# A change to a kernel

A Trainium2 kernel in raw Bass. Each change is traced through the code before it is run; then its result is given, and at the end why.

## The inputs

The reference program's inputs, by name, type and shape:

~~~text
L0_attn_x: float32 [1, 4096, 256]
L0_attn_in_ln_w: float32 [256]
L0_attn_in_ln_b: float32 [256]
L0_attn_q_ln_w: float32 [256]
L0_attn_q_ln_b: float32 [256]
L0_attn_k_ln_w: float32 [256]
L0_attn_k_ln_b: float32 [256]
L0_attn_out_ln_w: float32 [256]
L0_attn_out_ln_b: float32 [256]
L0_attn_W_in: float32 [256, 1024]
L0_attn_W_out: float32 [512, 256]
L0_attn_Wq: float32 [256, 512]
L0_attn_bq: float32 [512]
L0_attn_Wk: float32 [256, 512]
L0_attn_bk: float32 [512]
L0_attn_smear_factor: float32 [16]
L0_attn_log_scale: float32 [16]
L0_ffn_wqkv: float32 [2, 256, 1536]
L0_ffn_q_scale: float32 [2, 64]
L0_ffn_k_scale: float32 [2, 64]
L0_ffn_wo: float32 [2, 512, 256]
L0_ffn_ln_g: float32 [2, 256]
L0_ffn_ln_b: float32 [2, 256]
L0_ffn_w1: float32 [2, 256, 1364]
L0_ffn_b1: float32 [2, 1364]
L0_ffn_w2: float32 [2, 682, 256]
L0_ffn_b2: float32 [2, 256]
~~~

## The kernel

This version passes the check below. Parts that the changes do not touch are left out, as marked.

~~~python
from contextlib import ExitStack
import numpy as np
import concourse.bass as bass
from concourse import mybir
F32 = mybir.dt.float32
F32R = mybir.dt.float32r
ALU = mybir.AluOpType
ACT = mybir.ActivationFunctionType
AX_X = mybir.AxisListType.X
P = 128
D = 256
DC = D // P
TOKENS = 4096
NW = TOKENS // P
LAYERS = 2
NORM_ROWS = 10 * DC
UNITS = LAYERS * NW
EPS = 1e-5
MH, MD = 16, 32
ME = MH * MD
MG = ME // P
MR = P // MD
MV = MD + 1
H, HD = 8, 64
E = H * HD
HP = H // 2
QK_SCALE = 8.0
HID = int(D * 4 * 2 / 3)
HC = -(-HID // P)
HIDP = HC * P
TAIL = HID - (HC - 1) * P
ROWS = NORM_ROWS + LAYERS * 2 * HC
MASKED = -1e30
STEP_HEADS = {"a0": (0, 2), "a1": (1, 3), "b0": (4, 6), "b1": (5, 7)}
# ... lines 35 to 54 left out
    before = np.where(i >= j, f(0), f(MASKED)).astype(f)
# ... lines 56 to 62 left out
    at, n = {}, 0
    for name, a in parts.items():
        at[name] = (n, n + a.shape[1])
# ... lines 66 to 78 left out
    def __init__(self, k, c, low):
        self.k, self.c, self.low = k, c, low
        self.parity = c % 2
    def number(self):
        return 2 * self.k + self.c
    def back(self, d):
        return Unit(self.k, self.c - d, self.low - d)
    def exists(self):
        return self.low >= 0
    def turn(self):
        return self.k + self.c // 2
class Steps:
    def __init__(self, sem, names):
        self.sem, self.names, self.next = sem, names.split(), 0
    def done(self, name):
        assert self.names[self.next] == name, (self.names[self.next], name)
        self.next = (self.next + 1) % len(self.names)
        return self.sem
    def at(self, name, unit):
        return len(self.names) * unit.number() + self.names.index(name) + 1
def build(nc, x_d, in_w, in_b, q_w, q_b, k_w, k_b, out_w, out_b, W_in, W_out, Wq, bq, Wk, bk,
          smear, log_scale, wqkv, q_scale, k_scale, wo, ln_g, ln_b, w1, b1, w2, b2,
          table_d, rot_d, table_at, out_d):
    TW = table_d.shape[1]
    x2_d = nc.dram_tensor("x2_between_layers", [TOKENS, D], F32, kind="Internal").ap()
    s_d = nc.dram_tensor("s_between_passes", [TOKENS, D], F32, kind="Internal").ap()
    x_f = x_d.rearrange("a t d -> (a t) d")
    out_f = out_d.rearrange("a t d -> (a t) d")
    with ExitStack() as ctx:
        def sb(name, shape):
            return ctx.enter_context(nc.sbuf_tensor(name, shape, F32))
        def sb_halves(name, shape):
            with nc.sbuf_tensor(name + "_in", shape, F32) as loaded:
                pass
            return sb(name, shape), loaded
        def sem(name):
            return ctx.enter_context(nc.semaphore(name))
        table = sb("table", [P, TW])
        def tab(name):
            a, b = table_at[name]
            return table[:, a:b]
# ... lines 120 to 166 left out
        v_mix = sb("v_mix", [P, MH, MV])
# ... lines 168 to 172 left out
        k_dec = sb("k_dec", [P, ME])
# ... lines 174 to 193 left out
        kT = sb("kT", [P, 2, HP, 2, P])
# ... lines 195 to 218 left out
        bank = [ctx.enter_context(nc.psum_tensor(f"bank{i}", [P, 512], F32)) for i in range(8)]
        mix_bank = bank[0:2]
        proj_bank = bank[2]
        att_bank = bank[3:6]
        mlp_bank = bank[6:8]
        mix_pe = Steps(sem("mix_pe"), "xt q k v p qt kt kb s0 s1 s2 s3 o0 o1 st0 st1 gt wout")
        mix_act = Steps(sem("mix_act"), "xt exp tanh halo kt qt gt")
        mix_dve = Steps(sem("mix_dve"), "xl q k max p sum kscale kinv qeps v ksmear kdec "
                        "s0 s1 s2 s3 den0 rec0 o0 go0 den1 rec1 o1 go1 st0 st1 "
                        "ystat yaggr yvar")
# ... lines 229 to 233 left out
        proj_act = Steps(sem("proj_act"), "halo xt q k square v qt kt")
        proj_dve = Steps(sem("proj_dve"), "xl sqsum clip cos rot knorm ql kl")
        proj_pool = Steps(sem("proj_pool"), "table other inv")
        att_pe = Steps(sem("att_pe"), "sa0 sa1 sb0 sb1 ta0 ta1 pva tb0 tb1 pvb wo")
        att_act = Steps(sem("att_act"), "ea0 ea1 eb0 ta0 ta1 eb1 pva tb0 tb1 pvb")
# ... lines 239 to 241 left out
        mlp_pe = Steps(sem("mlp_pe"), "ht g0 a0 ga w2")
        mlp_act = Steps(sem("mlp_act"), "ht g0 ga")
        mlp_dve = Steps(sem("mlp_dve"), "stat aggr var hn a0 ga x2")
# ... lines 245 to 267 left out
        setup_dve = Steps(sem("setup_dve"), "cols spread bias rneg rcopy smear1 smear2 keep eps half mix_l "
                          "qkv_0 b1_0 w1_0 wo_0 qkv_1 wo_1 b1_1 w1_1")
        setup_pool = sem("setup_pool")
        SMALL_DMAS = 18 + 13
        MIX_W_DMAS = 4
        PADS = 3
        W1_DMAS = 2
        W2_DMAS = 2
        QKV_CUT = {0: 0, NW: 1}
        WO_CUT = {1: 0, NW + 1: 1}
        W1_FOLD = {1: 0, NW + 2: 1}
        POOL_SETUP = 5
        ONCE = Unit(0, 0, 0)
        block = ctx.enter_context(nc.Block())
        row = lambda u: bass.ds(u.number() * P, P)
        window = lambda u: u if u.low < NW else u.back(NW)
        layer = lambda u: 0 if u.low < NW else 1
        def halved(ap):
            return ap.bitcast(F32R)
# ... lines 287 to 299 left out
        def turn_bank(u, a):
            return proj_bank if u.low < NW else mix_bank[a]
        def norm_cols(n):
            return cols[:, n * DC:(n + 1) * DC]
        def streams(i):
            return (i if i.low < NW else None,
                    i if i.low < UNITS else None,
                    i.back(1) if 1 <= i.low < UNITS + 1 else None,
                    i.back(2) if 2 <= i.low < UNITS + 2 else None,
                    i.back(3) if i.low >= NW + 3 else None)
# ... lines 310 to 329 left out
            def everywhere(v):
                return v.unsqueeze(0).to_broadcast([P, v.shape[0]])
# ... lines 332 to 344 left out
            def load_wqkv(l):
                sp.dma_start(wqkv_in[:, 1, :, :], wqkv[l].rearrange("(c p) n -> p c n", p=P)).then_inc(wqkv_loaded, 16)
            def load_wo(l):
                sp.dma_start(wo_in[:, 1, :, :], wo[l].rearrange("(c p) n -> p c n", p=P)).then_inc(wo_loaded, 16)
            def load_w1(l):
                w1_v = w1[l].rearrange("(c p) (a n) -> p c a n", p=P, a=2)
                w1_t = w1_s[:, :, :].rearrange("p c (a n) -> p c a n", a=2)
                for a in range(2):
                    sp.dma_start(w1_t[:, :, a, 0:HID], w1_v[:, :, a, :]).then_inc(w1_loaded, 16)
            def load_w2(l):
                sp.dma_start(w2_s[:, 0:HC - 1, :],
                             w2[l][0:(HC - 1) * P, :].rearrange("(m p) n -> p m n", p=P)).then_inc(w2_loaded, 16)
                sp.dma_start(w2_s[0:TAIL, HC - 1, :], w2[l][(HC - 1) * P:HID, :]).then_inc(w2_loaded, 16)
            def load_b2(l):
                sp.dma_start(b2_s[:, :], everywhere(b2[l])).then_inc(b2_loaded, 16)
# ... lines 360 to 416 left out
                    sp.wait_ge(mlp_pe.sem, mlp_pe.at("ga", mlp_u))
# ... lines 418 to 453 left out
            def root(out, in_, w):
                return pool.tensor_tensor(out, in_, half_neg[:, 0:w], ALU.pow)
# ... lines 456 to 502 left out
                    pool.wait_ge(mix_act.sem, mix_act.at("kt", n))
# ... lines 504 to 540 left out
            def norm1(n):
                pool.wait_ge(norm_dve.sem, norm_dve.at("var", n))
                root(small_x[:, 1:2], small_x[:, 0:1], 1).then_inc(norm_pool.done("rstd"), 1)
            def norm2(n):
                pool.wait_ge(norm_dve.sem, norm_dve.at("var2", n))
                root(small_x[:, 3:4], small_x[:, 2:3], 1).then_inc(norm_pool.done("rstd2"), 1)
# ... lines 547 to 549 left out
            def copy(out, in_):
                return act.activation(out, in_, ACT.Copy)
# ... lines 552 to 562 left out
            def cut_qkv(l):
                act.wait_ge(wqkv_loaded, 16 * (l + 1))
                copy(halved(wqkv_s[:, 0, :, :]), wqkv_in[:, 1, :, :]).then_inc(setup_act.done(f"qkv_{l}"), 1)
            def cut_wo(l):
                act.wait_ge(wo_loaded, 16 * (l + 1))
                copy(halved(wo_s[:, 0, :, :]), wo_in[:, 1, :, :]).then_inc(setup_act.done(f"wo_{l}"), 1)
            def exps(step, a):
                s = list(STEP_HEADS).index(step)
                act.wait_ge(att_dve.sem, att_dve.at("m" + step, a))
                for j, h in enumerate(STEP_HEADS[step]):
                    c = 2 * s + j
                    ins = act.activation(prob[:, h, :], prob[:, h, :], ACT.Exp, bias=neg_max[:, c:c + 1],
                                         scale=QK_SCALE, accum_out=row_sum[:, c:c + 1])
                ins.then_inc(att_act.done("e" + step), 1)
            def turned(step, half, a, b):
                act.wait_ge(att_pe.sem, att_pe.at("t" + step, a))
                copy(pT[:, half, :, :], b[:, :].rearrange("p (b i) -> p b i", b=4))\
                    .then_inc(att_act.done("t" + step), 1)
# ... lines 581 to 610 left out
                    exps("b0", a)
# ... lines 612 to 615 left out
                    act.wait_ge(mlp_pe.sem, mlp_pe.at("ht", m))
# ... lines 617 to 628 left out
                    exps("b1", a)
# ... lines 630 to 638 left out
                    act.wait_ge(mlp_pe.sem, mlp_pe.at("g0", m))
# ... lines 640 to 648 left out
                    act.wait_ge(mix_pe.sem, mix_pe.at("kt", mix))
# ... lines 650 to 666 left out
                    act.wait_ge(mlp_pe.sem, mlp_pe.at("ga", m))
# ... lines 668 to 685 left out
                    act.wait_ge(proj_pe.sem, proj_pe.at("kt", proj))
# ... lines 687 to 697 left out
        def _(dve):
# ... lines 699 to 706 left out
            def pace():
                dve.memset(paced[:, :], 0.0)
            def norm1(n):
                p = n.parity
                dve.wait_ge(x_loaded[p], 16 * (n.turn() + 1))
                dve.bn_stats(stats_x[:, :], x_s[:, p, :]).then_inc(norm_dve.done("stat"), 1)
                dve.wait_ge(norm_dve.sem, norm_dve.at("stat", n))
                pace()
                dve.bn_aggr(mv_x[:, :], stats_x[:, :]).then_inc(norm_dve.done("aggr"), 1)
                dve.wait_ge(norm_dve.sem, norm_dve.at("aggr", n))
                dve.tensor_scalar(small_x[:, 0:1], mv_x[:, 1:2], EPS, None, ALU.add)\
                   .then_inc(norm_dve.done("var"), 1)
            def norm2(n):
                p = n.parity
                dve.wait_ge(norm_pool.sem, norm_pool.at("rstd", n))
                if n.back(2).exists():
                    dve.wait_ge(att_dve.sem, att_dve.at("x1", n.back(2)))
                dve.tensor_scalar(xn[:, p, :], x_s[:, p, :], mv_x[:, 0:1], small_x[:, 1:2],
                                  ALU.subtract, ALU.mult).then_inc(norm_dve.done("xn"), 1)
                dve.tensor_scalar(small_x[:, 2:3], mv_x[:, 1:2], small_x[:, 1:2], small_x[:, 1:2],
                                  ALU.mult, ALU.mult).then_inc(norm_dve.done("sq"), 1)
                dve.wait_ge(norm_dve.sem, norm_dve.at("sq", n))
                dve.tensor_scalar(small_x[:, 2:3], small_x[:, 2:3], EPS, None, ALU.add)\
                   .then_inc(norm_dve.done("var2"), 1)
            def norm3(n):
                p = n.parity
                dve.wait_ge(norm_pool.sem, norm_pool.at("rstd2", n))
                if n.back(1).exists():
                    dve.wait_ge(mix_pe.sem, mix_pe.at("xt", n.back(1)))
                dve.tensor_scalar(xh[:, :], xn[:, p, :], small_x[:, 3:4], None, ALU.mult)\
                   .then_inc(norm_dve.done("xh"), 1)
# ... lines 738 to 752 left out
            def weigh(step, a):
                s = list(STEP_HEADS).index(step)
                dve.wait_ge(att_act.sem, att_act.at("e" + step, a))
                dve.reciprocal(row_inv[:, 2 * s:2 * s + 2], row_sum[:, 2 * s:2 * s + 2])\
                   .then_inc(att_dve.done("r" + step), 1)
                dve.wait_ge(att_dve.sem, att_dve.at("r" + step, a))
                for j, h in enumerate(STEP_HEADS[step]):
                    c = 2 * s + j
                    ins = dve.tensor_scalar(prob[:, h, :], prob[:, h, :], row_inv[:, c:c + 1], None, ALU.mult)
                ins.then_inc(att_dve.done("n" + step), 1)
            def heads(ap):
                return ap.rearrange("p (h d) -> p h d", d=MD)
# ... lines 765 to 781 left out
            def state_add(mix, g):
                k = str(g // 2)
                b = mix_bank[g // 2][:, 0:2 * MR * MV].rearrange("p (g c) -> p g c", g=2)
                dve.wait_ge(mix_pe.sem, mix_pe.at("st" + k, mix))
                dve.wait_ge(mix_pool.sem, mix_pool.at("sdec", mix))
                for r in range(MR):
                    rows, cols = slice(r * MD, (r + 1) * MD), slice(r * MV, (r + 1) * MV)
                    ins = dve.tensor_tensor(state[rows, g:g + 2, cols], b[rows, :, cols],
                                            state[rows, g:g + 2, cols], ALU.add)
                ins.then_inc(mix_dve.done("st" + k), 1)
            def decay_scores(mix, r):
                b = mix_bank[r % 2][:, :].rearrange("p (g i) -> p g i", g=MG)
                dve.wait_ge(mix_pe.sem, mix_pe.at(f"s{r}", mix))
                dve.tensor_tensor(att[:, r, 0:MG // 2, :], b[:, 0:MG // 2, :], decay[:, r, :, :], ALU.mult)
                dve.tensor_tensor(att[:, r, MG // 2:MG, :], b[:, MG // 2:MG, :],
                                  causal.unsqueeze(1).to_broadcast([P, MG // 2, P]), ALU.mult)\
                   .then_inc(mix_dve.done(f"s{r}"), 1)
            def hidden_tail(m):
                bias = b1_s[layer(m)]
                dve.wait_ge(mlp_act.sem, mlp_act.at("ga", m))
                for j in range(4, HC):
                    ins = dve.scalar_tensor_tensor(hid[:, j, :], mlp_bank[0][:, (j - 2) * P:(j - 1) * P],
                                                   bias[:, j:j + 1], gel[:, j, :], ALU.add, ALU.mult)
                ins.then_inc(mlp_dve.done("ga"), 1)
            def first_norm():
                norm1(Unit(0, 0, 0))
                norm2(Unit(0, 0, 0))
                norm3(Unit(0, 0, 0))
# ... lines 810 to 837 left out
            def low(w, w_in, c, scale):
                return dve.scalar_tensor_tensor(halved(w[:, 1, c, :]), w_in[:, 1, c, :], norm_cols(scale)[:, c:c + 1],
                                                w[:, 0, c, :], ALU.mult, ALU.subtract)
# ... lines 841 to 845 left out
            def cut_qkv(l):
                dve.wait_ge(setup_act.sem, setup_act.at(f"qkv_{l}", ONCE))
                dve.tensor_tensor(halved(wqkv_s[:, 1, :, :]), wqkv_in[:, 1, :, :], wqkv_s[:, 0, :, :], ALU.subtract)\
                   .then_inc(setup_dve.done(f"qkv_{l}"), 1)
            def cut_wo(l):
                dve.wait_ge(setup_act.sem, setup_act.at(f"wo_{l}", ONCE))
                dve.tensor_tensor(halved(wo_s[:, 1, :, :]), wo_in[:, 1, :, :], wo_s[:, 0, :, :], ALU.subtract)\
                   .then_inc(setup_dve.done(f"wo_{l}"), 1)
            def low_out(a, first, name, steps):
                dve.wait_ge(att_act.sem, att_act.at(name, a))
                dve.tensor_tensor(halved(oT[:, 1, first:first + 2, :]),
                                  att_bank[0][:, 0:2 * P].rearrange("p (b i) -> p b i", b=2),
                                  oT[:, 0, first:first + 2, :], ALU.subtract).then_inc(att_dve.done(steps), 1)
            def low_turned(u, name, done, halves, b):
                dve.wait_ge(proj_act.sem, proj_act.at(name, u))
                dve.tensor_tensor(halved(halves[:, 1]), b[:, :].rearrange("p (g i) -> p g i", g=HP), halves[:, 0],
                                  ALU.subtract).then_inc(proj_dve.done(done), 1)
            def low_x(xt, b):
                return dve.tensor_tensor(halved(xt[:, 1, :, :]), b[:, 0:D].rearrange("p (c t) -> p c t", c=DC),
                                         xt[:, 0, :, :], ALU.subtract)
            def fold(l):
                at = NORM_ROWS + l * 2 * HC
                dve.wait_ge(setup_pe.sem, setup_pe.at(f"b1_{l}", ONCE))
                dve.tensor_tensor(b1_s[l][:, :], proj_bank[:, 0:2 * HC], cols[:, at:at + 2 * HC], ALU.add)\
                   .then_inc(setup_dve.done(f"b1_{l}"), 1)
                for c in range(DC):
                    ins = dve.tensor_scalar(w1_s[:, c, :], w1_s[:, c, :], norm_cols(6 + 2 * l)[:, c:c + 1],
                                            None, ALU.mult)
                ins.then_inc(setup_dve.done(f"w1_{l}"), 1)
            def body(i):
# ... lines 876 to 894 left out
                if m is not None:
# ... lines 896 to 902 left out
                    dve.tensor_scalar(small_h[:, 0:1], mv_h[:, 1:2], EPS, None, ALU.add)\
                       .then_inc(mlp_dve.done("var"), 1)
                if a is not None:
                    scores("a1", a, att_bank[1])
                if m is not None:
# ... lines 908 to 910 left out
                    dve.tensor_scalar(h_n[:, P:D], x1_shift[:, m.parity, :], mv_h[:, 0:1], small_h[:, 1:2],
                                      ALU.subtract, ALU.mult).then_inc(mlp_dve.done("hn"), 1)
                if a is not None:
                    scores("b0", a, att_bank[2])
                    weigh("a0", a)
                if mix is not None:
                    dve.wait_ge(mix_pe.sem, mix_pe.at("q", mix))
                    dve.tensor_tensor(qk[:, 0:ME], mix_bank[0][:, :], bias_mix[:, 2, :], ALU.add)\
                       .then_inc(mix_dve.done("q"), 1)
# ... lines 920 to 937 left out
                if mix is not None:
                    dve.wait_ge(mix_pe.sem, mix_pe.at("k", mix))
                    dve.tensor_tensor(qk[:, ME:2 * ME], mix_bank[1][:, :], bias_mix[:, 3, :], ALU.add)\
                       .then_inc(mix_dve.done("k"), 1)
                    dve.wait_ge(mix_dve.sem, mix_dve.at("k", mix))
                    dve.tensor_reduce(qk_max[:, :], heads(qk), AX_X, ALU.max).then_inc(mix_dve.done("max"), 1)
                if u is not None:
                    dve.wait_ge(proj_act.sem, proj_act.at("square", u))
                    dve.tensor_reduce(sq_sum[:, :], rot[:, :].rearrange("p (h d) -> p h d", d=HD), AX_X, ALU.add)\
                       .then_inc(proj_dve.done("sqsum"), 1)
                    dve.wait_ge(proj_dve.sem, proj_dve.at("sqsum", u))
                    dve.tensor_scalar(sq_clip[:, :], sq_sum[:, :], 1e-24, None, ALU.max)\
                       .then_inc(proj_dve.done("clip"), 1)
                if a is not None:
                    scores("b1", a, att_bank[2])
                if mix is not None:
                    dve.wait_ge(mix_pe.sem, mix_pe.at("p", mix))
                    dve.tensor_tensor(p_lin, mix_bank[1][:, :], bias_mix[:, 1, :], ALU.add)\
                       .then_inc(mix_dve.done("p"), 1)
                if mix is not None:
                    dve.wait_ge(mix_act.sem, mix_act.at("exp", mix))
                    dve.tensor_reduce(qk_sum[:, :], heads(qk), AX_X, ALU.add).then_inc(mix_dve.done("sum"), 1)
                    dve.wait_ge(mix_dve.sem, mix_dve.at("sum", mix))
                    dve.tensor_tensor(k_norm[:, :], qk_sum[:, MH:2 * MH], head_scale[:, :], ALU.mult)\
# ... lines 962 to 966 left out
                if mix is not None:
                    dve.wait_ge(mix_pe.sem, mix_pe.at("v", mix))
                    dve.tensor_tensor(v_mix[:, :, 0:MD], heads(mix_bank[0][:, :]), heads(bias_mix[:, 0, :]),
                                      ALU.add).then_inc(mix_dve.done("v"), 1)
                if a is not None:
                    weigh("b1", a)
                if u is not None:
                    four = lambda ap: ap.rearrange("p (a h d) -> p a h d", a=2, h=H)
                    dve.wait_ge(proj_pool.sem, proj_pool.at("table", u))
                    dve.tensor_tensor(four(rot[:, :]), four(raw[:, :]),
                                      rot_t[:, 0:2, :, :].rearrange("p a s f -> p a (s f)").unsqueeze(2)
                                      .to_broadcast([P, 2, H, HD]), ALU.mult).then_inc(proj_dve.done("cos"), 1)
                    dve.wait_ge(proj_pool.sem, proj_pool.at("other", u))
                    dve.wait_ge(proj_dve.sem, proj_dve.at("cos", u))
                    dve.tensor_tensor(rot[:, :], rot[:, :], rot_other[:, :], ALU.add)\
                       .then_inc(proj_dve.done("rot"), 1)
                if i.low in WO_CUT:
                    cut_wo(WO_CUT[i.low])
                if a is not None:
                    low_out(a, 0, "pva", "la")
                if mix is not None:
                    dve.wait_ge(mix_pool.sem, mix_pool.at("kkeep", mix))
                    for g in range(MG):
                        ins = dve.scalar_tensor_tensor(kT_mix[:, g, :], kT_raw[:, g, 0:P], smear_s[:, g:g + 1],
                                                       kT_mix[:, g, :], ALU.mult, ALU.add)
                    ins.then_inc(mix_dve.done("ksmear"), 1)
                if u is not None:
                    k_h = rot[:, E:2 * E].rearrange("p (h d) -> p h d", d=HD)
                    dve.wait_ge(proj_pool.sem, proj_pool.at("inv", u))
                    dve.wait_ge(proj_dve.sem, proj_dve.at("rot", u))
                    dve.tensor_tensor(k_h, k_h, inv_norm[:, u.parity, H:2 * H].unsqueeze(2).to_broadcast([P, H, HD]),
                                      ALU.mult).then_inc(proj_dve.done("knorm"), 1)
                if m is not None:
                    bias = b1_s[layer(m)]
                    dve.wait_ge(mlp_pe.sem, mlp_pe.at("a0", m))
                    dve.wait_ge(mlp_act.sem, mlp_act.at("g0", m))
                    for j in range(4):
                        ins = dve.scalar_tensor_tensor(hid[:, j, :], mlp_bank[1][:, j * P:(j + 1) * P],
                                                       bias[:, j:j + 1], gel[:, j, :], ALU.add, ALU.mult)
                    ins.then_inc(mlp_dve.done("a0"), 1)
                if m is not None and mix is None:
                    hidden_tail(m)
                if mix is not None:
                    dve.wait_ge(mix_pe.sem, mix_pe.at("kb", mix))
                    dve.tensor_tensor(heads(k_dec[:, :]), heads(mix_bank[1][:, :]),
                                      key_decay.unsqueeze(2).to_broadcast([P, MH, MD]), ALU.mult)\
                       .then_inc(mix_dve.done("kdec"), 1)
                if mix is not None:
                    decay_scores(mix, 0)
                if u is not None:
                    low_turned(u, "qt", "ql", qT, turn_bank(u, 0))
                if mix is not None:
                    decay_scores(mix, 1)
                if a is not None:
                    low_out(a, 2, "pvb", "lb")
                if mix is not None:
                    dve.wait_ge(mix_pool.sem, mix_pool.at("gate", mix))
                    for r in range(2, MR):
                        decay_scores(mix, r)
                if u is not None:
                    low_turned(u, "kt", "kl", kT[:, :, :, u.parity, :], turn_bank(u, 1))
                if m is not None and mix is not None:
                    hidden_tail(m)
                if nxt is not None:
                    norm1(nxt)
                if a is not None:
                    dve.wait_ge(att_pe.sem, att_pe.at("wo", a))
                    if layer(a) == 0:
                        res = xn
                    else:
                        res = x_res
                        dve.wait_ge(res_loaded[a.parity], 16 * (window(a).turn() + 1))
                    dve.tensor_tensor(x1[:, a.parity, :], att_bank[1][:, 0:D], res[:, a.parity, :], ALU.add)\
                       .then_inc(att_dve.done("x1"), 1)
# ... lines 1041 to 1043 left out
                    norm2(nxt)
                if mix is not None:
                    mix_read(mix, 2)
                if mix is not None:
                    state_add(mix, 0)
                if nxt is not None:
                    norm3(nxt)
                if mix is not None:
                    state_add(mix, 2)
                if m is not None:
                    dve.wait_ge(mlp_pe.sem, mlp_pe.at("w2", m))
                    dve.wait_ge(att_pool.sem, att_pool.at("x1b", m))
                    if layer(m) == 1:
                        dve.wait_ge(x2_stored, 16 * NW)
                    elif m.back(1).exists():
                        dve.wait_ge(x2_stored, 16 * m.number())
                    dve.tensor_tensor(x2[:, :], mlp_bank[1][:, 0:D], x1b[:, m.parity, :], ALU.add)\
                       .then_inc(mlp_dve.done("x2"), 1)
                if mix is not None:
                    b = mix_bank[1][:, 0:D]
                    dve.wait_ge(mix_pe.sem, mix_pe.at("wout", mix))
                    dve.bn_stats(stats_y[:, :], b).then_inc(mix_dve.done("ystat"), 1)
                    dve.wait_ge(mix_dve.sem, mix_dve.at("ystat", mix))
# ... lines 1067 to 1073 left out
        def _(pe):
            def mm(out, lhsT, rhs, first, last):
                return pe.matmul(out, lhsT, rhs, start=first, stop=last)
            def mm3(out, left, right, first, last):
                for n, (a, b) in enumerate(((1, 0), (0, 1), (0, 0))):
                    ins = pe.matmul(out, halved(left[:, a]), halved(right[:, b]), start=first and n == 0,
                                    stop=last and n == 2)
                return ins
            def transposes(out, parts):
                for j, part in enumerate(parts):
                    ins = pe.transpose(out[:, j * P:(j + 1) * P], part, ident)
                return ins
# ... lines 1086 to 1088 left out
            pe.transpose(bank[4][:, 0:ROWS], rows_in, ident[0:ROWS, 0:ROWS]).then_inc(setup_pe.done("cols"), 1)
            pe.wait_ge(setup_dve.sem, setup_dve.at("spread", ONCE))
            pe.wait_ge(mix_w_loaded, 16 * MIX_W_DMAS)
            for t in range(2):
                for c in range(DC):
                    ins = mm(bank[t][:, :], spread[:, 0, c, :], win_in[:, 1, c, t * ME:(t + 1) * ME], c == 0, c == DC - 1)
            ins.then_inc(setup_pe.done("vp"), 1)
            for n, (w, name) in enumerate(((wq_in, "q"), (wk_in, "k"))):
                for c in range(DC):
                    ins = mm(bank[2 + n][:, :], spread[:, 1 + n, c, :], w[:, 1, c, :], c == 0, c == DC - 1)
                ins.then_inc(setup_pe.done(name), 1)
            pe.wait_ge(setup_dve.sem, setup_dve.at("mix_l", ONCE))
            pe.wait_ge(setup_pool, POOL_SETUP)
            def fold(i, l):
                pe.wait_ge(w1_loaded, 16 * W1_DMAS * (l + 1))
                pe.wait_ge(proj_act.sem, proj_act.at("kt", i.back(1)))
                for j in range(2 * HC):
                    for c in range(DC):
                        ins = mm(proj_bank[:, j:j + 1], w1_s[:, c, j * P:(j + 1) * P],
                                 norm_cols(7 + 2 * l)[:, c:c + 1], c == 0, c == DC - 1)
                ins.then_inc(setup_pe.done(f"b1_{l}"), 1)
                pe.wait_ge(setup_dve.sem, setup_dve.at(f"b1_{l}", ONCE))
            def att_scores(step, a, b):
                for j, h in enumerate(STEP_HEADS[step]):
                    rows = slice(HD * (h % 2), HD * (h % 2) + HD)
                    ins = mm3(b[:, j * 2 * P:(j + 1) * 2 * P], qT[rows, :, h // 2, :],
                              kT[rows, :, h // 2, :, :].rearrange("p t s j -> p t (s j)"), True, True)
                ins.then_inc(att_pe.done("s" + step), 1)
            def att_turn(step, a, b):
                pe.wait_ge(att_dve.sem, att_dve.at("n" + step, a))
                parts = [prob[:, h, s * P:(s + 1) * P] for h in STEP_HEADS[step] for s in range(2)]
                transposes(b, parts).then_inc(att_pe.done("t" + step), 1)
            def att_values(half, a, b):
                for s in range(2):
                    for j, h in enumerate(STEP_HEADS[f"{half}{s}"]):
                        out = b[HD * (h % 2):HD * (h % 2) + HD, j * P:(j + 1) * P]
                        for slot in range(2):
                            ins = mm(out, v_loc[:, slot, h * HD:(h + 1) * HD], pT[:, s, 2 * j + slot, :],
                                     slot == 0, slot == 1)
                ins.then_inc(att_pe.done("pv" + half), 1)
            def mix_linear(mix, step, b, w, col):
                for c in range(DC):
                    ins = mm3(b[:, :], xhT[:, :, c, :], w[:, :, c, col:col + ME], c == 0, c == DC - 1)
                ins.then_inc(mix_pe.done(step), 1)
            def proj_linear(u, step, col):
                for c in range(DC):
                    ins = mm3(proj_bank[:, :], xT[:, :, c, 1 - c:1 - c + P], wqkv_s[:, :, c, col:col + E],
                              c == 0, c == DC - 1)
                ins.then_inc(proj_pe.done(step), 1)
            def hidden(m, b, at, first, count):
                for j in range(count):
                    for c in range(DC):
                        ins = mm(b[:, (at + j) * P:(at + j + 1) * P], w1_s[:, c, (first + j) * P:(first + j + 1) * P],
                                 hT_n[:, c, :], c == 0, c == DC - 1)
                return ins
            def out_projection(a):
                if window(a).low == 0:
                    pe.wait_ge(setup_dve.sem, setup_dve.at(f"wo_{layer(a)}", ONCE))
                pe.wait_ge(att_dve.sem, att_dve.at("lb", a))
                for g in range(HP):
                    ins = mm3(att_bank[1][:, 0:D], oT[:, :, g, :], wo_s[:, :, g, :], g == 0, g == HP - 1)
                ins.then_inc(att_pe.done("wo"), 1)
            def turn_q(u):
                if u.low < NW:
                    pe.wait_ge(proj_act.sem, proj_act.at("v", u))
                if u.low == NW:
                    pe.wait_ge(y_dve.sem, y_dve.at("yn", u.back(1)))
                pe.wait_ge(proj_dve.sem, proj_dve.at("rot", u))
                transposes(turn_bank(u, 0), [rot[:, g * P:(g + 1) * P] for g in range(HP)])\
                    .then_inc(proj_pe.done("qt"), 1)
            def turn_k(u):
                if u.low < NW:
                    pe.wait_ge(proj_dve.sem, proj_dve.at("ql", u))
                pe.wait_ge(proj_dve.sem, proj_dve.at("knorm", u))
                transposes(turn_bank(u, 1), [rot[:, E + g * P:E + (g + 1) * P] for g in range(HP)])\
                    .then_inc(proj_pe.done("kt"), 1)
            def mlp_out(m, first, last):
                if first == 0:
                    if window(m).low == 0:
                        pe.wait_ge(w2_loaded, 16 * W2_DMAS * (layer(m) + 1))
                    pe.wait_ge(mlp_dve.sem, mlp_dve.at("a0", m))
                if last > 4:
                    pe.wait_ge(mlp_dve.sem, mlp_dve.at("ga", m))
                for j in range(first, last):
                    ins = mm(mlp_bank[1][:, 0:D], hid[:, j, :], w2_s[:, j, :], j == 0, j == HC - 1)
                if last == HC:
                    ins.then_inc(mlp_pe.done("w2"), 1)
            def mix_scores(mix, r):
                steps, name = [(mix_act, "kt"), (mix_dve, "kdec"), (mix_dve, "s0"), (mix_dve, "s1")][r]
                pe.wait_ge(steps.sem, steps.at(name, mix))
                rows = slice(r * MD, (r + 1) * MD)
                for g in range(MG):
                    ins = mm(mix_bank[r % 2][:, g * P:(g + 1) * P], kT_mix[rows, g, :], qT_mix[rows, g, :],
                             True, True)
                ins.then_inc(mix_pe.done(f"s{r}"), 1)
            def mix_out(mix, k):
                for g in (2 * k, 2 * k + 1):
                    q_g = qT_dec[:, g, :] if g < MG // 2 else qT_mix[:, g, :]
                    at = (g % 2) * MR * MV
                    mm(mix_bank[k][:, at:at + MR * MV], q_g, state[:, g, :], True, False)
                    for r in range(MR):
                        ins = mm(mix_bank[k][:, at + r * MV:at + (r + 1) * MV], att[:, r, g, :],
                                 v_mix[:, g * MR + r, :], False, r == MR - 1)
                ins.then_inc(mix_pe.done(f"o{k}"), 1)
            def body(i):
                mix, u, a, m, f = streams(i)
                if i.low in W1_FOLD:
                    fold(i, W1_FOLD[i.low])
                if u is not None:
                    if layer(u) == 0:
                        pe.wait_ge(norm_dve.sem, norm_dve.at("xn", u))
                        src = xn
                    else:
                        pe.wait_ge(x_loaded[u.parity], 16 * (u.turn() + 1))
                        src = x_s
                    if u.back(1).exists():
                        if u.low <= NW:
                            pe.wait_ge(proj_dve.sem, proj_dve.at("kl", u.back(1)))
                        else:
                            pe.wait_ge(proj_act.sem, proj_act.at("v", u.back(1)))
                    transposes(proj_bank, [src[:, u.parity, c * P:(c + 1) * P] for c in range(DC)])\
                        .then_inc(proj_pe.done("xt"), 1)
                if mix is not None:
                    pe.wait_ge(norm_dve.sem, norm_dve.at("xh", mix))
                    if mix.back(1).exists():
                        pe.wait_ge(mix_act.sem, mix_act.at("gt", mix.back(1)))
                    transposes(mix_bank[0], [xh[:, c * P:(c + 1) * P] for c in range(DC)])\
                        .then_inc(mix_pe.done("xt"), 1)
                if a is not None:
                    pe.wait_ge(proj_dve.sem, proj_dve.at("kl", a))
                    if a.back(1).exists():
                        pe.wait_ge(att_dve.sem, att_dve.at("lb", a.back(1)))
                    att_scores("a0", a, att_bank[0])
                if a is not None:
                    if a.back(1).exists():
                        pe.wait_ge(att_dve.sem, att_dve.at("x1", a.back(1)))
                    att_scores("a1", a, att_bank[1])
                if u is not None:
                    if window(u).low == 0:
                        pe.wait_ge(setup_dve.sem, setup_dve.at(f"qkv_{layer(u)}", ONCE))
                    pe.wait_ge(proj_dve.sem, proj_dve.at("xl", u))
                    proj_linear(u, "q", 0)
                if a is not None:
                    if a.back(1).exists():
                        pe.wait_ge(att_act.sem, att_act.at("tb1", a.back(1)))
                    att_scores("b0", a, att_bank[2])
                if mix is not None:
                    pe.wait_ge(mix_dve.sem, mix_dve.at("xl", mix))
                    mix_linear(mix, "q", mix_bank[0], wq_s, 0)
                if u is not None:
                    pe.wait_ge(proj_act.sem, proj_act.at("q", u))
                    proj_linear(u, "k", E)
                if mix is not None:
                    if mix.back(1).exists():
                        pe.wait_ge(y_dve.sem, y_dve.at("yn", mix.back(1)))
                    mix_linear(mix, "k", mix_bank[1], wk_s, 0)
                if m is not None:
                    pe.wait_ge(mlp_dve.sem, mlp_dve.at("hn", m))
                    if m.back(1).exists():
                        pe.wait_ge(mlp_dve.sem, mlp_dve.at("x2", m.back(1)))
                    transposes(mlp_bank[1], [h_n[:, c * P:(c + 1) * P] for c in range(DC)])\
                        .then_inc(mlp_pe.done("ht"), 1)
                if a is not None:
                    pe.wait_ge(att_dve.sem, att_dve.at("sb0", a))
                    att_scores("b1", a, att_bank[2])
                if a is not None:
                    att_turn("a0", a, att_bank[0])
                if mix is not None:
                    pe.wait_ge(mix_dve.sem, mix_dve.at("q", mix))
                    mix_linear(mix, "v", mix_bank[0], win_s, 0)
                if a is not None:
                    att_turn("a1", a, att_bank[1])
                if mix is not None:
                    pe.wait_ge(mix_dve.sem, mix_dve.at("k", mix))
                    mix_linear(mix, "p", mix_bank[1], win_s, ME)
                if m is not None:
                    if window(m).low == 0:
                        pe.wait_ge(setup_dve.sem, setup_dve.at(f"w1_{layer(m)}", ONCE))
                    pe.wait_ge(mlp_act.sem, mlp_act.at("ht", m))
                    if m.back(1).exists():
                        pe.wait_ge(mlp_dve.sem, mlp_dve.at("ga", m.back(1)))
                    hidden(m, mlp_bank[0], 0, HC, 4).then_inc(mlp_pe.done("g0"), 1)
                if a is not None:
                    pe.wait_ge(att_act.sem, att_act.at("ta1", a))
                    pe.wait_ge(proj_act.sem, proj_act.at("v", a))
                    att_values("a", a, att_bank[0])
                if m is not None:
                    hidden(m, mlp_bank[1], 0, 0, 4).then_inc(mlp_pe.done("a0"), 1)
                if mix is not None:
                    pe.wait_ge(mix_act.sem, mix_act.at("exp", mix))
                    pe.wait_ge(mix_dve.sem, mix_dve.at("p", mix))
                    transposes(mix_bank[1], [qk[:, g * P:(g + 1) * P] for g in range(MG)])\
                        .then_inc(mix_pe.done("qt"), 1)
                if mix is not None:
                    pe.wait_ge(mix_pool.sem, mix_pool.at("kn", mix))
                    pe.wait_ge(mix_dve.sem, mix_dve.at("v", mix))
                    transposes(mix_bank[0], [qk[:, ME + g * P:ME + (g + 1) * P] for g in range(MG)])\
                        .then_inc(mix_pe.done("kt"), 1)
                if a is not None:
                    att_turn("b0", a, att_bank[1])
                if u is not None and mix is None:
                    pe.wait_ge(proj_act.sem, proj_act.at("k", u))
                    proj_linear(u, "v", 2 * E)
                if a is not None:
                    att_turn("b1", a, att_bank[2])
                if m is not None:
                    pe.wait_ge(mlp_act.sem, mlp_act.at("g0", m))
                    hidden(m, mlp_bank[0], 0, HC + 4, 2)
                    hidden(m, mlp_bank[0], 2, 4, 2).then_inc(mlp_pe.done("ga"), 1)
                if u is not None and mix is not None:
                    pe.wait_ge(proj_act.sem, proj_act.at("k", u))
                    proj_linear(u, "v", 2 * E)
                if a is not None:
                    pe.wait_ge(att_act.sem, att_act.at("tb1", a))
                    pe.wait_ge(att_dve.sem, att_dve.at("la", a))
                    att_values("b", a, att_bank[0])
                if mix is not None:
                    pe.wait_ge(mix_dve.sem, mix_dve.at("ksmear", mix))
                    pe.wait_ge(mix_act.sem, mix_act.at("qt", mix))
                    transposes(mix_bank[1], [kT_mix[:, g, :] for g in range(MG)]).then_inc(mix_pe.done("kb"), 1)
                if mix is not None:
                    mix_scores(mix, 0)
                if u is not None:
                    turn_q(u)
                if m is not None and mix is None:
                    mlp_out(m, 0, 4)
                if mix is not None:
                    mix_scores(mix, 1)
                if u is not None and mix is None:
                    turn_k(u)
                if mix is not None:
                    for r in range(MR // 2, MR):
                        mix_scores(mix, r)
                if u is not None and mix is not None:
                    turn_k(u)
                if a is not None:
                    out_projection(a)
                if mix is not None:
                    pe.wait_ge(mix_pool.sem, mix_pool.at("qdec", mix))
                    if mix.back(1).exists():
                        pe.wait_ge(mix_dve.sem, mix_dve.at("st1", mix.back(1)))
                    pe.wait_ge(mix_dve.sem, mix_dve.at("s3", mix))
                    mix_out(mix, 0)
                if m is not None and mix is not None:
                    mlp_out(m, 0, 3)
                if mix is not None:
                    mix_out(mix, 1)
                if m is not None and mix is not None:
                    mlp_out(m, 3, 4)
                if mix is not None:
                    for k in range(2):
                        pe.wait_ge(mix_dve.sem, mix_dve.at(f"o{k}", mix))
                        for g in (2 * k, 2 * k + 1):
                            at = (g % 2) * MR * MV
                            ins = mm(mix_bank[k][:, at:at + MR * MV], k_dec[:, g * P:(g + 1) * P],
                                     v_mix[:, g * MR:(g + 1) * MR, :].rearrange("p h d -> p (h d)"), True, True)
                        ins.then_inc(mix_pe.done(f"st{k}"), 1)
                if m is not None:
                    mlp_out(m, 4, 5)
                if mix is not None:
                    pe.wait_ge(mix_dve.sem, mix_dve.at("st0", mix))
                    pe.wait_ge(mix_dve.sem, mix_dve.at("go1", mix))
                    transposes(mix_bank[0], [go[:, g * P:(g + 1) * P] for g in range(MG)])\
                        .then_inc(mix_pe.done("gt"), 1)
                if m is not None:
                    mlp_out(m, 5, HC)
                if mix is not None:
                    pe.wait_ge(mix_act.sem, mix_act.at("gt", mix))
                    pe.wait_ge(mix_dve.sem, mix_dve.at("st1", mix))
                    for g in range(MG):
                        ins = mm(mix_bank[1][:, 0:D], goT[:, g, :], wout_s[:, g, :], g == 0, g == MG - 1)
                    ins.then_inc(mix_pe.done("wout"), 1)
            iterations(pe, body)
_INS = ["x", "in_ln_w", "in_ln_b", "q_ln_w", "q_ln_b", "k_ln_w", "k_ln_b", "out_ln_w", "out_ln_b",
        "W_in", "W_out", "Wq", "bq", "Wk", "bk", "smear_factor", "log_scale"]
_FFN = ["wqkv", "q_scale", "k_scale", "wo", "ln_g", "ln_b", "w1", "b1", "w2", "b2"]
def kernel(**inputs):
# ... lines 1366 to 1372 left out
    for name, a in named:
        a = np.ascontiguousarray(inputs[name] if a is None else a)
        arrays[f"in_{name}"] = a
        args.append(nc.dram_tensor(f"in_{name}", a.shape, mybir.dt.from_np(a.dtype), kind="ExternalInput").ap())
    out = nc.dram_tensor("out_0", [1, TOKENS, D], F32, kind="ExternalOutput").ap()
# ... lines 1378 to 1381 left out
~~~

## The check

Each version is built for the chip and then run in the instruction-level simulator with its race detector on. The run must end, and the outputs must be finite and agree with the reference within bounds. A version can fail by a data race, a semaphore race, a deadlock, NaN or inf, wrong values, a read of memory that it has not written, or a refusal by the build. The simulator fills memory that was never written with NaN and refuses most reads of bytes that still belong to an earlier tile.

## Change 1, to the kernel above

~~~diff
--- before.py
+++ after.py
@@ -1013,18 +1013,18 @@
                        .then_inc(mix_dve.done("kdec"), 1)
                 if mix is not None:
                     decay_scores(mix, 0)
+                if mix is not None:
+                    decay_scores(mix, 1)
                 if u is not None:
                     low_turned(u, "qt", "ql", qT, turn_bank(u, 0))
-                if mix is not None:
-                    decay_scores(mix, 1)
+                if u is not None and mix is None:
+                    low_turned(u, "kt", "kl", kT[:, :, :, u.parity, :], turn_bank(u, 1))
                 if a is not None:
                     low_out(a, 2, "pvb", "lb")
                 if mix is not None:
                     dve.wait_ge(mix_pool.sem, mix_pool.at("gate", mix))
                     for r in range(2, MR):
                         decay_scores(mix, r)
-                if u is not None:
-                    low_turned(u, "kt", "kl", kT[:, :, :, u.parity, :], turn_bank(u, 1))
                 if m is not None and mix is not None:
                     hidden_tail(m)
                 if nxt is not None:
@@ -1050,6 +1050,8 @@
                     norm3(nxt)
                 if mix is not None:
                     state_add(mix, 2)
+                if u is not None and mix is not None:
+                    low_turned(u, "kt", "kl", kT[:, :, :, u.parity, :], turn_bank(u, 1))
                 if m is not None:
                     dve.wait_ge(mlp_pe.sem, mlp_pe.at("w2", m))
                     dve.wait_ge(att_pool.sem, att_pool.at("x1b", m))
@@ -1099,9 +1101,14 @@
                 ins.then_inc(setup_pe.done(name), 1)
             pe.wait_ge(setup_dve.sem, setup_dve.at("mix_l", ONCE))
             pe.wait_ge(setup_pool, POOL_SETUP)
+            def proj_bank_free(u):
+                if u.low <= NW:
+                    pe.wait_ge(proj_dve.sem, proj_dve.at("kl", u.back(1)))
+                else:
+                    pe.wait_ge(proj_act.sem, proj_act.at("v", u.back(1)))
             def fold(i, l):
                 pe.wait_ge(w1_loaded, 16 * W1_DMAS * (l + 1))
-                pe.wait_ge(proj_act.sem, proj_act.at("kt", i.back(1)))
+                proj_bank_free(i)
                 for j in range(2 * HC):
                     for c in range(DC):
                         ins = mm(proj_bank[:, j:j + 1], w1_s[:, c, j * P:(j + 1) * P],
@@ -1162,6 +1169,20 @@
                 pe.wait_ge(proj_dve.sem, proj_dve.at("knorm", u))
                 transposes(turn_bank(u, 1), [rot[:, E + g * P:E + (g + 1) * P] for g in range(HP)])\
                     .then_inc(proj_pe.done("kt"), 1)
+            def first_gates(m):
+                if window(m).low == 0:
+                    pe.wait_ge(setup_dve.sem, setup_dve.at(f"w1_{layer(m)}", ONCE))
+                pe.wait_ge(mlp_act.sem, mlp_act.at("ht", m))
+                if m.back(1).exists():
+                    pe.wait_ge(mlp_dve.sem, mlp_dve.at("ga", m.back(1)))
+                hidden(m, mlp_bank[0], 0, HC, 4).then_inc(mlp_pe.done("g0"), 1)
+            def state_sum(mix, k):
+                pe.wait_ge(mix_dve.sem, mix_dve.at(f"o{k}", mix))
+                for g in (2 * k, 2 * k + 1):
+                    at = (g % 2) * MR * MV
+                    ins = mm(mix_bank[k][:, at:at + MR * MV], k_dec[:, g * P:(g + 1) * P],
+                             v_mix[:, g * MR:(g + 1) * MR, :].rearrange("p h d -> p (h d)"), True, True)
+                ins.then_inc(mix_pe.done(f"st{k}"), 1)
             def mlp_out(m, first, last):
                 if first == 0:
                     if window(m).low == 0:
@@ -1202,10 +1223,7 @@
                         pe.wait_ge(x_loaded[u.parity], 16 * (u.turn() + 1))
                         src = x_s
                     if u.back(1).exists():
-                        if u.low <= NW:
-                            pe.wait_ge(proj_dve.sem, proj_dve.at("kl", u.back(1)))
-                        else:
-                            pe.wait_ge(proj_act.sem, proj_act.at("v", u.back(1)))
+                        proj_bank_free(u)
                     transposes(proj_bank, [src[:, u.parity, c * P:(c + 1) * P] for c in range(DC)])\
                         .then_inc(proj_pe.done("xt"), 1)
                 if mix is not None:
@@ -1223,15 +1241,15 @@
                     if a.back(1).exists():
                         pe.wait_ge(att_dve.sem, att_dve.at("x1", a.back(1)))
                     att_scores("a1", a, att_bank[1])
+                if a is not None:
+                    if a.back(1).exists():
+                        pe.wait_ge(att_act.sem, att_act.at("tb1", a.back(1)))
+                    att_scores("b0", a, att_bank[2])
                 if u is not None:
                     if window(u).low == 0:
                         pe.wait_ge(setup_dve.sem, setup_dve.at(f"qkv_{layer(u)}", ONCE))
                     pe.wait_ge(proj_dve.sem, proj_dve.at("xl", u))
                     proj_linear(u, "q", 0)
-                if a is not None:
-                    if a.back(1).exists():
-                        pe.wait_ge(att_act.sem, att_act.at("tb1", a.back(1)))
-                    att_scores("b0", a, att_bank[2])
                 if mix is not None:
                     pe.wait_ge(mix_dve.sem, mix_dve.at("xl", mix))
                     mix_linear(mix, "q", mix_bank[0], wq_s, 0)
@@ -1256,18 +1274,15 @@
                 if mix is not None:
                     pe.wait_ge(mix_dve.sem, mix_dve.at("q", mix))
                     mix_linear(mix, "v", mix_bank[0], win_s, 0)
+                if m is not None and mix is None:
+                    first_gates(m)
                 if a is not None:
                     att_turn("a1", a, att_bank[1])
                 if mix is not None:
                     pe.wait_ge(mix_dve.sem, mix_dve.at("k", mix))
                     mix_linear(mix, "p", mix_bank[1], win_s, ME)
-                if m is not None:
-                    if window(m).low == 0:
-                        pe.wait_ge(setup_dve.sem, setup_dve.at(f"w1_{layer(m)}", ONCE))
-                    pe.wait_ge(mlp_act.sem, mlp_act.at("ht", m))
-                    if m.back(1).exists():
-                        pe.wait_ge(mlp_dve.sem, mlp_dve.at("ga", m.back(1)))
-                    hidden(m, mlp_bank[0], 0, HC, 4).then_inc(mlp_pe.done("g0"), 1)
+                if m is not None and mix is not None:
+                    first_gates(m)
                 if a is not None:
                     pe.wait_ge(att_act.sem, att_act.at("ta1", a))
                     pe.wait_ge(proj_act.sem, proj_act.at("v", a))
@@ -1279,18 +1294,18 @@
                     pe.wait_ge(mix_dve.sem, mix_dve.at("p", mix))
                     transposes(mix_bank[1], [qk[:, g * P:(g + 1) * P] for g in range(MG)])\
                         .then_inc(mix_pe.done("qt"), 1)
+                if a is not None:
+                    att_turn("b0", a, att_bank[1])
+                if u is not None and mix is None:
+                    pe.wait_ge(proj_act.sem, proj_act.at("k", u))
+                    proj_linear(u, "v", 2 * E)
+                if a is not None:
+                    att_turn("b1", a, att_bank[2])
                 if mix is not None:
                     pe.wait_ge(mix_pool.sem, mix_pool.at("kn", mix))
                     pe.wait_ge(mix_dve.sem, mix_dve.at("v", mix))
                     transposes(mix_bank[0], [qk[:, ME + g * P:ME + (g + 1) * P] for g in range(MG)])\
                         .then_inc(mix_pe.done("kt"), 1)
-                if a is not None:
-                    att_turn("b0", a, att_bank[1])
-                if u is not None and mix is None:
-                    pe.wait_ge(proj_act.sem, proj_act.at("k", u))
-                    proj_linear(u, "v", 2 * E)
-                if a is not None:
-                    att_turn("b1", a, att_bank[2])
                 if m is not None:
                     pe.wait_ge(mlp_act.sem, mlp_act.at("g0", m))
                     hidden(m, mlp_bank[0], 0, HC + 4, 2)
@@ -1319,8 +1334,6 @@
                 if mix is not None:
                     for r in range(MR // 2, MR):
                         mix_scores(mix, r)
-                if u is not None and mix is not None:
-                    turn_k(u)
                 if a is not None:
                     out_projection(a)
                 if mix is not None:
@@ -1336,15 +1349,11 @@
                 if m is not None and mix is not None:
                     mlp_out(m, 3, 4)
                 if mix is not None:
-                    for k in range(2):
-                        pe.wait_ge(mix_dve.sem, mix_dve.at(f"o{k}", mix))
-                        for g in (2 * k, 2 * k + 1):
-                            at = (g % 2) * MR * MV
-                            ins = mm(mix_bank[k][:, at:at + MR * MV], k_dec[:, g * P:(g + 1) * P],
-                                     v_mix[:, g * MR:(g + 1) * MR, :].rearrange("p h d -> p (h d)"), True, True)
-                        ins.then_inc(mix_pe.done(f"st{k}"), 1)
+                    state_sum(mix, 0)
                 if m is not None:
                     mlp_out(m, 4, 5)
+                if mix is not None:
+                    state_sum(mix, 1)
                 if mix is not None:
                     pe.wait_ge(mix_dve.sem, mix_dve.at("st0", mix))
                     pe.wait_ge(mix_dve.sem, mix_dve.at("go1", mix))
@@ -1352,6 +1361,8 @@
                         .then_inc(mix_pe.done("gt"), 1)
                 if m is not None:
                     mlp_out(m, 5, HC)
+                if u is not None and mix is not None:
+                    turn_k(u)
                 if mix is not None:
                     pe.wait_ge(mix_act.sem, mix_act.at("gt", mix))
                     pe.wait_ge(mix_dve.sem, mix_dve.at("st1", mix))
~~~

### Trace

1. Hunks in order.
 - DVE body: `decay_scores(mix, 1)` goes ahead of `low_turned(u, "qt", ...)`. The "kl" step goes right after "ql" when mix is None, and after `state_add(mix, 2)` when mix exists. Buffers: att, qT, kT, proj_bank or mix_bank.
 - PE: new helper `proj_bank_free`, used by `fold` (replacing its wait on proj_act "kt") and by the xt transposes.
 - PE: new helpers `first_gates` and `state_sum`, holding moved code.
 - PE: `att_scores("b0")` goes ahead of proj "q" (att_bank[2]).
 - PE: `first_gates` goes ahead of `att_turn("a1")` when mix is None.
 - PE: `att_turn` b0 and b1, and the mix-less proj "v", go ahead of mix "kt".
 - PE: `turn_k` with mix moves from before `out_projection` to after `mlp_out(m, 5, HC)`.
 - PE: `state_sum(mix, 1)` goes after `mlp_out(m, 4, 5)`.

2. Do the step counters still match? proj_dve lists "... knorm ql kl": in both DVE branches ql precedes kl, once per unit. mix_dve lists "s0 s1 s2 s3 den0 ...": s1 still follows s0. att_pe lists "sa0 sa1 sb0 sb1 ta0 ta1 pva tb0 tb1 pvb wo", and b0 still falls between a1 and b1. mix_pe has qt, kt, kb and st0, st1, gt, wout in order; mlp_pe has ht g0 a0 ga w2 in order. proj_pe has v, qt, kt in order. No `done` assertion fires.

3. Does "kl" pick the right branch and bank? In `streams`, mix is i for i.low < 32 and u is i for i.low < 64. With mix, u.low < NW, so `turn_bank` is proj_bank; without mix, u.low is 32 to 63 and the banks are mix_bank[0] and [1]. Both branches together cover every u exactly once.

4. Late `turn_k`, mix present: is proj_bank safe between turn_q and turn_k? The PE writes it in xt, q, k, v, qt, kt, and nothing else falls between qt and kt. `pe.wait_ge(proj_dve.sem, proj_dve.at("ql", u))` stands in turn_k. ql itself waits on proj_act "qt", so both readers of the q transposes have finished. The next write is xt of u+1, or fold.

5. Fold at i.low = 1. Formerly kl(0) sat before state_add on DVE, so the PE's wait for st1 ahead of wout covered DVE's read of proj_bank. Now kl(0) follows st1, so that cover is gone. Is it replaced? `proj_bank_free(i)` waits on proj_dve "kl" of unit 0, whose chain holds both the ACT copy and the DVE subtract. At i.low = 34 it takes the else branch, proj_act "v" of unit 33; unit 33 turned in mix_bank, so its last proj_bank use is the v copy, and xl came before q. Closed by the helper's two branches.

6. The xt write uses the same two branches as before. At u.low = 32 the wait is kl(31), which is in the mix branch at the end of body 31. At u.low = 33 it is v(32). Both are published in an earlier body.

7. rot: turn_k now reads it later. DVE's next write, "cos" of u+1, is after kl(u) in DVE's order, and kl(u) waits on ACT's kt, which waits on the PE. The "square" producer on ACT for u+1 follows ACT's own wait `proj_pe.at("kt", proj)`. No overlap.

8. kT slot u.parity: attention a = u-1 reads both slots, u-2 sharing parity with u. ACT and DVE write only after the PE's kt, and the Trainium skill's TensorE page states that matmuls start and complete in program order, so the earlier scores have read. Attention of u waits on `proj_dve.at("kl", a)`. That wait also covers the delayed kl.

9. Cycle through the late kl? Take body 5 with mix. The PE runs out_projection, mix_out 0, mlp_out, mix_out 1, state_sum 0, mlp_out(4,5), state_sum 1, gt, mlp_out(5,HC), turn_k, then wout. DVE runs hidden_tail, norm1, x1, mix_read(mix, 0), norm2, mix_read(mix, 2), st0, norm3, st1, kl, x2, ystat. Before turn_k the PE needs lb, ga, o0, o1, st0, go1, knorm and ql, all ahead of kl on DVE. kl needs ACT "kt", which needs turn_k, which waits on nothing behind kl. wout needs st1, ahead of kl, and ACT "gt", after turn_k on the PE. x2 and ystat come after kl and only w2 and wout feed them. No cycle between PE and DVE.

10. ACT in that chain: its body is partly left out. The printed order is ga wait, then a gap, then the kt wait. ACT waiting on proj kt now holds back whatever follows. If pvb were copied after kt, out_projection would wait on lb, lb on pvb, and turn_k would never come. The pvb and gt lines are left out, so neither place is fixed by a printed line. gt is harmless on either side, since the PE issues gt before turn_k and waits for its copy after. No printed line puts pvb after kt.

11. mix None, kl early on DVE (body 40): the PE runs att_values b, turn_q, mlp_out(0,4), turn_k, out_projection. mlp_out(0,4) waits on a0, issued earlier on DVE. turn_k waits on knorm. So kl completes without needing lb, whichever order ACT has for pvb and kt.

12. mix None, mix_bank reuse: turn_q(41) writes mix_bank[0] after rot(41), which on DVE is after ql(40) and kl(40). At u.low = 32 turn_q waits on y_dve "yn" of unit 31. Closed.

13. `att_scores("b0")` earlier: it waits on att_act "tb1" of a-1, which the PE already awaited in the previous body before att_values b. att_bank[2] then has no pending reader. proj q's waits stay with it.

14. `first_gates` before `att_turn("a1")`, mix None: it waits on mlp_act "ht". Could ACT reach ht only after "ta1"? ACT prints `exps("b0", a)`, four missing lines, then the wait for mlp_pe "ht". eb0 waits for DVE's mb0, which of the PE's b steps needs sb0, already issued. A ta1 copy in that gap would block, a ta0 copy or a projection copy would not. att_act's list permits either; the gap is left out. The "ga" wait for m-1 is DVE's previous body. mlp_bank[0] is therefore free.

15. att_turn b0 and b1 before mix "kt": tb0 writes att_bank[1], whose ta1 reader was awaited before att_values a. tb1 writes att_bank[2] after nb1, behind sb1's readers. DVE's printed work before weigh b1 needs mix v and exp, none needing mix kt; `exps("b1", a)` on ACT precedes its wait on mix "kt". If ACT copies mix kt before tb0, the PE still issues kt without waiting on tb0. pT half 0 is rewritten only after att_values a, in PE order.

16. `state_sum(mix, 1)` after mlp_out(4,5): that call waits on mlp_dve "ga", which hidden_tail publishes before mix_read. The w2 sum accumulates in mlp_bank[1] and the state sums in mix_bank, so no start flag reaches another open group; the Trainium skill's PSUM page confines first_mm's clearing to the bank written. gt still waits st0 and go1, wout still waits st1.

17. `decay_scores(mix, 1)` before ql: s1's PE matmuls come after turn_q, and mix_scores(1) waits on kdec, ahead of s0 on DVE. turn_q's transposes need rot only (or v), so PE reaches s1 without ql. mix_scores 2 and 3 wait on s0 and s1 before overwriting their banks. turn_k needs ql later. Closed.

18. Weighing. No new operand, dtype or buffer appears. The riskiest new access is fold's write of proj_bank against the delayed kl read, and `proj_bank_free(i)` closes it. What stays open is ACT's unseen order around pvb/kt and ht/ta1, where a misplacement would deadlock; the printed lines do not show one. The forecast is a pass.

Verdict before the run: it passes the check (chance of passing: 80 in 100).

### Result

The version passed the check.

## Why change 1 passed

A near version failed with a data race:

~~~text
PsumBankConflict: PSUM bank conflict (core 0): PE WRITE(bank2) and the earlier DVE READ(bank2) both use PSUM bank 2, partitions 0-31, and nothing orders them: the earlier instruction is DVE instruction #88 and engine PE is only synchronized with DVE instructions through #87.
Prior Instruction I-2651 : DVE TensorTensor wait:S[proj_act]>=8 out=[dt.float32r@kT_set+1024:[[2048, 128], [256, 4], [1, 128]]] in=[dt.float32@bank2_set:[[512, 128], [1, 512]], dt.float32@kT_set:[[2048, 128], [256, 4], [1, 128]]] op=AluOpType.subtract  update:S[proj_dve]++1
[cut]
~~~

From that version to this one:

~~~diff
--- before.py
+++ after.py
@@ -1102,7 +1102,12 @@
             pe.wait_ge(setup_dve.sem, setup_dve.at("mix_l", ONCE))
             pe.wait_ge(setup_pool, POOL_SETUP)
+            def proj_bank_free(u):
+                if u.low <= NW:
+                    pe.wait_ge(proj_dve.sem, proj_dve.at("kl", u.back(1)))
+                else:
+                    pe.wait_ge(proj_act.sem, proj_act.at("v", u.back(1)))
             def fold(i, l):
                 pe.wait_ge(w1_loaded, 16 * W1_DMAS * (l + 1))
-                pe.wait_ge(proj_act.sem, proj_act.at("kt", i.back(1)))
+                proj_bank_free(i)
                 for j in range(2 * HC):
                     for c in range(DC):
@@ -1219,8 +1224,5 @@
                         src = x_s
                     if u.back(1).exists():
-                        if u.low <= NW:
-                            pe.wait_ge(proj_dve.sem, proj_dve.at("kl", u.back(1)))
-                        else:
-                            pe.wait_ge(proj_act.sem, proj_act.at("v", u.back(1)))
+                        proj_bank_free(u)
                     transposes(proj_bank, [src[:, u.parity, c * P:(c + 1) * P] for c in range(DC)])\
                         .then_inc(proj_pe.done("xt"), 1)
~~~

The place most easily broken is `fold` in body 1. It writes `proj_bank`, which is bank 2, ahead of the xt transposes.

In the kernel before the change its wait, `proj_act.at("kt", i.back(1))`, covered only ACT's copy. DVE's subtract for "kl" also reads that bank. It was covered because kl(0) stood before `state_add` on DVE, and the PE waits for `mix_dve.at("st1", mix)` ahead of wout in body 0.

The change puts kl directly after `state_add(mix, 2)`, so st1 no longer implies it. `proj_bank_free(i)` instead waits on `proj_dve.at("kl", u.back(1))`.

The near version has the late kl but the old wait. Its message names DVE #88, a TensorTensor subtract that waits for proj_act>=8 (unit 0's "kt", the last of eight steps), reads bank2 and writes kT at +1024, the low half: kl(0). The PE is synchronized only through #87, likely st1's last add. The PE write is not named; it is likely fold's first matmul, because unit 1's xt already waits for kl(0) there.

At body 34 the helper waits for "v" of unit 33, whose turns use mix_bank. The deciding rule comes from code and message; the Trainium skill's PSUM page agrees that two engines on one bank and quadrant at once collide.

The trace in hindsight. Step 5 decided it: lost st1 cover, closed by the helper. At least three phrases are false.

Step 9: "only w2 and wout feed them". The x2 add also waits for `att_pool.at("x1b", m)` and `x2_stored`.

Step 17: "need rot only (or v)". With mix, `turn_q` waits for both `proj_act.at("v", u)` and `proj_dve.at("rot", u)`. Step 14: "or a projection copy would not". That holds for the q and k copies only. Without mix, the PE issues proj "v" after `first_gates`, so a v copy ahead of ACT's ht step would block just as a ta1 copy would.

None of the three alters the outcome.

Step 2's order for proj_pe rests on a left-out list. Steps 10 and 14 rest on left-out ACT lines; the pass settles that no deadlock arises there in the simulator. Their chip behaviour is not run.

To carry over. When a read of a PSUM bank moves later on one engine, check every writer of that bank on other engines, including rare ones such as a once-per-layer fold, for a wait that still covers the moved read rather than one that covered it only through the old program order.
